# A change to a kernel

A Trainium2 kernel in Tile. Each change is traced through the code before it is run; then its result is given, and at the end why.

## The inputs

From the reference program:

~~~python
kernel_name = 'mk_recurrent_d2_jaxref_r4_bf0de0'
~~~

The reference program's inputs, by name, type and shape:

~~~text
L0_attn_x: float32 [4, 2048, 256]
L0_attn_Wqkv: float32 [768, 256]
L0_attn_Wout: float32 [256, 256]
L0_ffn_weight_fp8: float32 [256, 256]
L0_ffn_bias: float32 [256]
L0_ffn_input_scale: float32 [1]
L0_ffn_weight_scale: float32 [1]
L1_attn_wq: float32 [256, 256]
L1_attn_bq: float32 [256]
L1_attn_wk: float32 [256, 256]
L1_attn_bk: float32 [256]
L1_attn_wv: float32 [256, 256]
L1_attn_bv: float32 [256]
L1_attn_wo: float32 [256, 256]
L1_attn_bo: float32 [256]
L1_ffn_wg: float32 [256, 8]
L1_ffn_w1: float32 [8, 256, 1024]
L1_ffn_b1: float32 [8, 1024]
L1_ffn_w2: float32 [8, 1024, 256]
L1_ffn_b2: float32 [8, 256]
~~~

## The kernel

This version passes the check below. Parts that the changes do not touch are left out, as marked.

~~~python
from contextlib import ExitStack
import numpy as np
import concourse.bass as bass
import concourse.tile as tile
from concourse import mybir
from concourse._compat import with_exitstack
from concourse.masks import make_identity
F32 = mybir.dt.float32
I32 = mybir.dt.int32
BF16 = mybir.dt.bfloat16
F32R = mybir.dt.float32r
AF = mybir.ActivationFunctionType
ALU = mybir.AluOpType
AX = mybir.AxisListType
PSUM = bass.MemoryType.PSUM
DRAM = bass.MemoryType.DRAM
P = 128
B, M, D = 4, 2048, 256
H, HD = 16, 16
NT = B * M // P
TPB = M // P
SEG, DIL = 512, 8
NSEG = B * M // SEG
SPT = SEG // P
KN = SEG // DIL
BLK = 64
E, HID = 8, 1024
CAP = 2 * (B * M // E)
NSLOT = E * CAP
LN_EPS = 1e-5
FP8_MAX = 448.0
SCALE = HD ** -0.5
NEG = -1e30
def bc(ap, shape):
    return ap.to_broadcast(list(shape))
@with_exitstack
def d2_kernel(ctx: ExitStack, tc: tile.TileContext, t: dict):
    nc = tc.nc
    x_d = t["x"].rearrange("b m d -> (b m) d")
    out_d = t["out"].rearrange("b m d -> (b m) d")
    const = ctx.enter_context(tc.tile_pool(name="const", bufs=1))
    dram = ctx.enter_context(tc.tile_pool(name="dram", bufs=1, space=DRAM))
    first = ExitStack()
    ps_sc = first.enter_context(tc.tile_pool(name="ps_sc", bufs=2, space=PSUM))
    ps_mm = first.enter_context(tc.tile_pool(name="ps_mm", bufs=4, space=PSUM))
    def sc_tile():
        return ps_sc.tile([P, 2, 512], F32, tag="sc", name="sc")
    def mm_tile():
        return ps_mm.tile([P, 512], F32, tag="mm", name="mm")
    eout = dram.tile([NSLOT, D], F32, tag="eout", name="eout")
    x1_d = dram.tile([B * M, D], F32, tag="x1_d", name="x1_d")
    xn_d = dram.tile([B * M + 1, D], F32, tag="xn_d", name="xn_d")
    yT_d = dram.tile([NSEG, P, 2, SEG], F32, tag="yT_d", name="yT_d")
    VW = H * (HD + 1) + 15
    xT_d = dram.tile([NSEG, P, 2, SEG], F32, tag="xT_d", name="xT_d")
    qk_d = dram.tile([NSEG, 2, 2, HD, H, SEG], F32, tag="qk_d", name="qk_d")
    nm_d = dram.tile([NSEG, 4, 2, 4 * SEG], F32, tag="nm_d", name="nm_d")
    zm_d = dram.tile([2, 4 * SEG], F32, tag="zm_d", name="zm_d")
    va_d = dram.tile([NSEG, P, SPT, VW], F32, tag="va_d", name="va_d")
    den_d = dram.tile([NSEG, H, SEG], F32, tag="den_d", name="den_d")
    rec_d = dram.tile([NSEG, H, SEG], F32, tag="rec_d", name="rec_d")
# ... lines 62 to 64 left out
    }
    def rows(d, n):
        return d[n * SEG : (n + 1) * SEG, :].rearrange("(a p) d -> p a d", p=P)
    ident = const.tile([P, P], F32, tag="ident", name="ident")
    make_identity(nc, ident)
    nhalf = const.tile([P, NT], F32, tag="nhalf", name="nhalf")
    nc.gpsimd.memset(nhalf, -0.5)
    minus = const.tile([P, SPT], F32, tag="minus", name="minus")
    nc.gpsimd.memset(minus, -1.0)
    gates = const.tile([P, 2, NT], F32, tag="gates", name="gates")
    slot_g = const.tile([P, 2, NT], I32, tag="slot_g", name="slot_g")
    source = const.tile([P, NSLOT // P], I32, tag="source", name="source")
    wqk = const.tile([P, 2, 2 * D], F32, tag="wqk", name="wqk")
    bqk = const.tile([P, 4], F32, tag="bqk", name="bqk")
    pp = ctx.enter_context(tc.tile_pool(name="pp", bufs=2))
    logits = const.tile([P, NT, E], F32, tag="logits", name="logits")
    oh = const.tile([P, 2, NT, E], BF16, tag="oh", name="oh")
    kmax = const.tile([P, 2, NT], F32, tag="kmax", name="kmax")
    erev = const.tile([P, 1, E], F32, tag="erev", name="erev")
    nc.gpsimd.iota(
        erev[:, 0, :], pattern=[[-1, E]], base=E, channel_multiplier=0,
        allow_small_or_imprecise_dtypes=True,
    )
    def choose(pool, tiles):
        n = tiles.stop - tiles.start
        FULL = [P, n, E]
        sm = pool.tile(FULL, F32, tag="sm", name="sm")
        key = pool.tile(FULL, F32, tag="key", name="key")
        red = pool.tile([P, n], F32, tag="red", name="red")
        lg = logits[:, tiles, :]
        nc.vector.tensor_reduce(red, lg, AX.X, ALU.max)
        nc.vector.tensor_tensor(sm, lg, bc(red[:, :, None], FULL), ALU.subtract)
        nc.scalar.activation(sm, sm, AF.Exp)
        yield
        nc.vector.tensor_reduce(red, sm, AX.X, ALU.add)
        nc.vector.reciprocal(red, red)
        yield
        nc.vector.tensor_tensor(sm, sm, bc(red[:, :, None], FULL), ALU.mult)
        for k in range(2):
            top, km, hot = gates[:, k, tiles], kmax[:, k, tiles], oh[:, k, tiles, :]
            nc.vector.tensor_reduce(top, sm, AX.X, ALU.max)
            yield
            nc.vector.tensor_tensor(key, sm, bc(top[:, :, None], FULL), ALU.is_equal)
            nc.vector.tensor_tensor(key, key, bc(erev, FULL), ALU.mult)
            yield
            nc.vector.tensor_reduce(km, key, AX.X, ALU.max)
            nc.vector.tensor_tensor(hot, key, bc(km[:, :, None], FULL), ALU.is_equal)
            yield
            if k == 0:
                nc.vector.scalar_tensor_tensor(
                    sm.rearrange("p t e -> p (t e)"), hot.rearrange("p t e -> p (t e)"),
                    -2.0, sm.rearrange("p t e -> p (t e)"), ALU.mult, ALU.add,
                )
        nc.vector.tensor_tensor(red, gates[:, 0, tiles], gates[:, 1, tiles], ALU.add)
        nc.vector.reciprocal(red, red)
        nc.vector.tensor_tensor(
            gates[:, :, tiles], gates[:, :, tiles], bc(red[:, None, :], [P, 2, n]), ALU.mult
        )
        yield
    def load_wT(pool, ap, tag, n=D):
        w = pool.tile([P, 2, n], F32, tag=tag, name=tag)
        nc.scalar.dma_start(out=w, in_=ap.rearrange("(c p) n -> p c n", p=P))
        return w
    def load_row(pool, ap, tag, n):
        w = pool.tile([P, n], F32, tag=tag, name=tag)
        nc.scalar.dma_start(out=w, in_=ap.partition_broadcast(P))
        return w
    def ln_stats(small, x, mv, rstd):
        st = small.tile([P, SPT, 6], F32, tag="bn", name="bn")
        for a in range(SPT):
            nc.vector.bn_stats(st[:, a, :], x[:, a, :])
            nc.vector.bn_aggr(mv[:, a, :], st[:, a, :])
        ve = small.tile([P, SPT], F32, tag="ve", name="ve")
        nc.vector.tensor_scalar(ve, mv[:, :, 1], LN_EPS, None, ALU.add)
        nc.gpsimd.tensor_tensor(rstd, ve, nhalf[:, :SPT], ALU.pow)
    def normalize(out, x, mean, rstd):
        nc.vector.tensor_scalar(out, x, mean, rstd, ALU.subtract, ALU.mult)
    def project(b, bank, late=True, sub=nc.vector):
        for i in range(4 * b, 4 * b + 4):
            xT = pp.tile([P, 2, SEG], F32, tag="xT", name="xT", bufs=1)
            nc.sync.dma_start(out=xT, in_=xT_d[i])
            tab = pp.tile([P, 2, SEG], F32, tag="tab", name="tab", bufs=1)
            nc.sync.dma_start(out=tab, in_=t["rope"][i % 4])
            yield 0
            for cc in range(4):
                pq = bank()
                for c in range(2):
                    nc.tensor.matmul(
                        pq, lhsT=wqk[:, c, cc * P : (cc + 1) * P], rhs=xT[:, c, :],
                        start=(c == 0), stop=(c == 1),
                    )
                    if c == 0 and late:
                        yield -0.95
                if not late:
                    yield 1.9
                hl = pp.tile([P, 2, SEG], F32, tag="hl", name="hl")
                ra = hl[:, 1, :]
                rb = pp.tile([P, SEG], F32, tag="rb", name="rb", bufs=1)
                halves = ((slice(0, 64), slice(64, P)), (slice(64, P), slice(0, 64)))
                if late:
                    pb = hl[:, 0, :]
                    nc.vector.tensor_scalar(pb, pq, bqk[:, cc : cc + 1], None, ALU.add)
                    nc.vector.tensor_tensor(ra, pb, tab[:, 0, :], ALU.mult)
                    for lo, hi in halves:
                        nc.vector.tensor_tensor(rb[lo, :], pb[hi, :], tab[hi, 1, :], ALU.mult)
                else:
                    nc.vector.scalar_tensor_tensor(
                        ra, pq, bqk[:, cc : cc + 1], tab[:, 0, :], ALU.add, ALU.mult
                    )
                    for lo, hi in halves:
                        nc.vector.scalar_tensor_tensor(
                            rb[lo, :], pq[hi, :], bqk[hi, cc : cc + 1], tab[hi, 1, :],
                            ALU.add, ALU.mult,
                        )
                (nc.vector if late else nc.gpsimd).tensor_tensor(ra, ra, rb, ALU.add)
                nc.scalar.copy(hl[:, 0, :].bitcast(F32R), ra)
                sub.tensor_tensor(ra, ra, hl[:, 0, :], ALU.subtract)
                to = qk_d[i, cc // 2].rearrange("p (s f) (c h) n -> c s h f p n", s=2, c=2)
                for part in range(2):
                    for half in range(2):
                        nc.sync.dma_start(
                            out=to[cc % 2, half, :, :, part],
                            in_=hl[64 * half : 64 * half + 64, part, :],
                        )
                yield 0.95 if late else 0
    with ExitStack() as l0:
        w0 = l0.enter_context(tc.tile_pool(name="w0", bufs=1))
        p2 = l0.enter_context(tc.tile_pool(name="l0p2", bufs=2))
        small = l0.enter_context(tc.tile_pool(name="l0small", bufs=4))
# ... lines 194 to 197 left out
        w8 = w0.tile([P, 2, D], BF16, tag="w8", name="w8")
        zscale = w0.tile([P, 1], F32, tag="zscale", name="zscale")
# ... lines 200 to 204 left out
        inv_isc = w0.tile([P, 1], F32, tag="inv_isc", name="inv_isc")
        def scale_params():
            nc.vector.tensor_copy(w8, w8f)
            nc.vector.tensor_scalar(zscale, wsc, isc, 0.5, ALU.mult, ALU.mult)
            nc.vector.tensor_scalar(bias, bias, 0.5, None, ALU.mult)
        hmask = w0.tile([P, 2], F32, tag="hmask", name="hmask")
        dmask = w0.tile([P, 2], F32, tag="dmask", name="dmask")
        zero = w0.tile([1, D], F32, tag="zero", name="zero")
        nc.gpsimd.memset(zero, 0.0)
        def load_masks():
            nc.sync.dma_start(out=hmask, in_=t["hmask"])
            nc.sync.dma_start(out=dmask, in_=t["dmask"])
            nc.sync.dma_start(out=xn_d[B * M :, :], in_=zero)
            nc.sync.dma_start(
                out=zm_d.rearrange("p (r n) -> (p r) n", n=D)[None],
                in_=bc(zero[:, None, :], [1, 8 * SEG // D, D]),
            )
        sel = w0.tile([P, 2, 32], F32, tag="sel", name="sel")
        nc.vector.memset(sel, 0.0)
        def select():
            for c in range(2):
                nc.vector.tensor_copy(sel[:, c, 2 * c : 2 * c + 2], dmask)
        vas = []
        for i in range(2):
            v_ = w0.tile([P, SPT, VW], F32, tag=f"vas{i}", name=f"vas{i}")
            nc.gpsimd.memset(v_, 1.0)
            vas.append(v_)
        STEPS = 8
        plan = {}
        def at(step, f, *args):
            plan.setdefault(step, []).append((f, args))
        def segment(g):
            t0 = STEPS * g
            v = {}
            def load():
                v["x"] = x = p2.tile([P, SPT, D], F32, tag="x", name="x", bufs=6)
                nc.sync.dma_start(out=x, in_=rows(x_d, g))
            def stats(key):
                mv = small.tile([P, SPT, 2], F32, tag="mv" + key, name="mv")
                rstd = small.tile([P, SPT], F32, tag="rstd" + key, name="rstd")
                ln_stats(small, v["x"], mv, rstd)
                v["mv"], v["rstd"] = mv, rstd
            def norm_x():
                v["xn"] = xn = p2.tile([P, SPT, D], F32, tag="xn", name="xn", bufs=1)
                for a in range(SPT):
                    normalize(
                        xn[:, a, :], v["x"][:, a, :], v["mv"][:, a, 0:1], v["rstd"][:, a : a + 1]
                    )
            def norm1():
                mr = small.tile([P, SPT], F32, tag="mr", name="mr")
                nc.gpsimd.tensor_tensor(mr, v["mv"][:, :, 0], v["rstd"], ALU.mult)
                nc.gpsimd.tensor_tensor(mr, mr, minus[:, :SPT], ALU.mult)
                v["mr"] = mr
            def norm_x1():
                v["x1n"] = xn = p2.tile([P, SPT, D], F32, tag="x1n", name="x1n", bufs=1)
                for a in range(SPT):
                    nc.scalar.activation(
                        xn[:, a, :], v["x"][:, a, :], AF.Identity,
                        scale=v["rstd"][:, a : a + 1], bias=v["mr"][:, a : a + 1],
                    )
            def turn_x(c):
                if c == 0:
                    v["xnT"] = p2.tile([P, 2, SEG], F32, tag="xnT", name="xnT")
                    v["xdil"] = p2.tile([P, 2, 2, KN], F32, tag="xdil", name="xdil")
                    v["xs"] = p2.tile([P, 2, SEG], F32, tag="xs", name="xs")
# ... lines 270 to 276 left out
                for u in range(2):
                    nc.gpsimd.tensor_copy(v["xdil"][:, c, u, :], v["xnT"][:, c, ::DIL])
            def to_fp8(half):
                xs = v["xs"]
                if half == 0:
                    nc.vector.tensor_scalar(xs, xs, FP8_MAX, -FP8_MAX, ALU.min, ALU.max)
                    return
                mag = p2.tile([P, 2, SEG], F32, tag="mag", name="mag", bufs=1)
# ... lines 285 to 289 left out
                v["xq"] = xq = p2.tile([P, 2, SEG], BF16, tag="xq", name="xq", bufs=5)
                nc.gpsimd.tensor_tensor(xq, xs, mag, ALU.subtract)
            def q_proj(ec):
                if ec == 0:
                    v["qT"] = p2.tile([P, 2, SEG], F32, tag="qT", name="qT")
                pq = mm_tile()
                for c in range(2):
                    nc.tensor.matmul(
                        pq, lhsT=wqkv[:, c, ec * P : (ec + 1) * P], rhs=v["xnT"][:, c, :],
                        start=(c == 0), stop=(c == 1),
                    )
                nc.scalar.mul(v["qT"][:, ec, :], pq, SCALE)
            def kv_proj():
# ... lines 303 to 316 left out
                v["kbd"] = kbd = p2.tile([P, 2, 2, KN], F32, tag="kbd", name="kbd")
                v["vbd"] = vbd = p2.tile([P, 8, 2, HD], F32, tag="vbd", name="vbd", bufs=3)
# ... lines 319 to 328 left out
            def scores0(ec):
                scs = [sc_tile(), sc_tile()]
                for pr in (2, 3, 0, 1):
                    r0 = 32 * pr
                    nc.tensor.matmul(
                        scs[pr // 2][:, pr % 2, :],
                        lhsT=v["kbd"][r0 : r0 + 32, ec, :, :].rearrange("p u k -> p (u k)"),
                        rhs=v["qT"][r0 : r0 + 32, ec, :], start=True, stop=True,
                    )
                v["sc", ec] = scs
            def weigh(i):
                scv = v["sc", i // 2][i % 2].rearrange("p u (n m) -> p (u n) m", m=BLK)
                cm = small.tile([P, 2 * SEG // BLK], F32, tag="cm", name="cm")
                nc.vector.tensor_reduce(cm, scv, AX.X, ALU.max)
                w = p2.tile([P, 2, SEG], F32, tag="w", name="w", bufs=6)
                nc.vector.tensor_tensor(
                    w.rearrange("p u (n m) -> p (u n) m", m=BLK), scv,
                    bc(cm[:, :, None], [P, 2 * SEG // BLK, BLK]), ALU.subtract,
                )
                nc.scalar.activation(w, w, AF.Exp)
                v["w", i] = w
            def values(c):
# ... lines 351 to 358 left out
                if c == 0:
                    v["num"] = p2.tile([P, 2, SEG], F32, tag="num", name="num")
# ... lines 361 to 371 left out
                v["dn"] = dn = p2.tile([P, SEG], F32, tag="dn", name="dn")
                nc.scalar.copy(dn, den)
            def store_sums():
                dn = v["dn"]
                to = den_d[g].rearrange("(c t u) n -> c u t n", c=2, u=2)
                for c in range(2):
                    for u in range(2):
                        nc.sync.dma_start(out=to[c, u], in_=dn[2 * c + u :: 32, :])
            def sums(stage):
                if stage == 0:
                    v["dc"] = small.tile([P, 64], F32, tag="dc", name="dc")
# ... lines 383 to 394 left out
                elif stage == 3:
                    v["rec"] = p2.tile([P, 2, SEG], F32, tag="rec", name="rec", bufs=1)
# ... lines 397 to 401 left out
                else:
                    v["yT"] = p2.tile([P, 2, SEG], F32, tag="yT", name="yT", bufs=1)
                    nc.vector.tensor_tensor(v["yT"], v["num"], v["rec"], ALU.mult)
            def outputs(p):
# ... lines 406 to 414 left out
                v["z", p] = z = p2.tile([P, 2, D], F32, tag="z", name="z")
# ... lines 416 to 419 left out
                v["s", p] = s = p2.tile([P, 2, D], F32, tag="s", name="s")
                nc.scalar.copy(s, po.rearrange("p (u d) -> p u d", u=2))
            def squash(p):
                v["th", p] = th = p2.tile([P, 2, D], F32, tag="th", name="th")
                nc.scalar.activation(th, v["z", p], AF.Tanh)
            def gate(p):
                z, s, x = v["z", p], v["s", p], v["x"][:, 2 * p : 2 * p + 2, :]
                nc.vector.scalar_tensor_tensor(z, v["th", p], 1.0, z, ALU.add, ALU.mult)
                nc.gpsimd.tensor_tensor(s, s, z, ALU.mult)
                nc.gpsimd.tensor_tensor(x, x, s, ALU.add)
            def store():
                nc.sync.dma_start(out=rows(x1_d, g), in_=v["x"])
            def turn_x1(p):
                if p == 0:
                    v["x1nT"] = p2.tile([P, 2, SEG], F32, tag="x1nT", name="x1nT", bufs=1)
# ... lines 435 to 445 left out
            def values1(a):
                pv = mm_tile()
                for c in range(2):
                    nc.tensor.matmul(
                        pv[:, : D + E], lhsT=v["x1nT"][:, c, a * P : (a + 1) * P],
                        rhs=wvg[:, c, :], start=(c == 0), stop=(c == 1),
                    )
                nc.scalar.copy(
                    vas[g % 2][:, a, : H * (HD + 1)].rearrange("p (h d) -> p h d", d=HD + 1)[:, :, 0:HD],
                    pv[:, :D].rearrange("p (h d) -> p h d", d=HD),
                )
                nc.scalar.copy(logits[:, g * SPT + a, :], pv[:, D : D + E])
            def store_x1n():
                nc.sync.dma_start(out=rows(xn_d, g), in_=v["x1n"])
            def store1():
                nc.sync.dma_start(out=xT_d[g], in_=v["x1nT"])
                nc.sync.dma_start(out=va_d[g], in_=vas[g % 2])
# ... lines 463 to 501 left out
        EARLY = 14
# ... lines 503 to 514 left out
    w1p = ctx.enter_context(tc.tile_pool(name="w1p", bufs=1))
    wo = load_wT(w1p, t["woT"], "wo")
    bo = load_row(w1p, t["bo"], "bo", D)
    ROWS = 4 * HD + 2
    ps = [[w1p.tile([P, 4, SEG], F32, tag=f"{s_}{n}", name=f"{s_}{n}") for n in range(m)]
# ... lines 520 to 522 left out
    VG = 4 * (HD + 1) + 15
    ps.append([w1p.tile([P, SPT, VG], F32, tag=f"va{n}", name=f"va{n}") for n in range(6)])
    made_qk, made_nm = set(), set()
    class Places:
        def __init__(self, free, load, there, phases=(0, 1)):
            self.free, self.load, self.there = list(free), load, there
            self.want = [
                (b, ph, g, i) for b in range(B) for ph in phases for g in range(4)
                for i in range(4)
            ]
            self.at = {}
        def fetch(self):
            while self.want and self.free and self.there(*self.want[0]):
                key = self.want.pop(0)
                self.at[key] = self.free.pop(0)
                self.load(self.at[key], *key)
        def done(self, *key):
            self.free.append(self.at.pop(key))
            self.fetch()
    def load_k(kT, b, ph, g, i):
        src = qk_d[4 * b + i, 1].rearrange("p d h n -> (p d) h n")[:, 4 * g : 4 * g + 4, :]
        for u in range(2):
            nc.sync.dma_start(out=kT[32 * u : 32 * u + 32, :, :], in_=src)
    def load_q(qT, b, ph, g, i):
        for n in range(4):
            nc.sync.dma_start(
                out=qT[HD * n : HD * n + HD, :, :],
                in_=qk_d[4 * b + i, 0, n // 2, :, 4 * g : 4 * g + 4, :],
            )
        nm = nm_d[4 * b + i, g] if ph else zm_d
        nc.sync.dma_start(out=qT[4 * HD : ROWS, :, :], in_=nm.rearrange("p (h n) -> p h n", h=4))
    def load_v(va, b, ph, g, i):
        h0 = 4 * g * (HD + 1)
        nc.sync.dma_start(out=va, in_=va_d[4 * b + i, :, :, h0 : h0 + VG])
# ... lines 557 to 562 left out
    def fetch():
        ks.fetch()
        qs.fetch()
# ... lines 566 to 569 left out
    exp_pool = exs.enter_context(tc.tile_pool(name="ex", bufs=2))
    exp_w = [None] * 4
    def load_w1(e):
        w1 = exp_pool.tile([P, 2, HID], F32, tag="w1", name="w1", bufs=1)
        nc.sync.dma_start(out=w1, in_=t["w1"][e].rearrange("(c p) n -> p c n", p=P))
        b1 = exp_pool.tile([P, 8], F32, tag="b1", name="b1")
        nc.sync.dma_start(out=b1, in_=t["b1"][e])
        exp_w[:2] = w1, b1
    def load_w2(e):
        w2 = exp_pool.tile([P, 8, D], F32, tag="w2", name="w2", bufs=1)
        nc.sync.dma_start(out=w2, in_=t["w2"][e].rearrange("(c p) n -> p c n", p=P))
        b2 = exp_pool.tile([P, D], F32, tag="b2", name="b2", bufs=1)
        nc.sync.dma_start(out=b2, in_=t["b2"][e].partition_broadcast(P))
        exp_w[2:] = w2, b2
    load_w1(0)
    load_w2(0)
    with ExitStack() as rt:
        rp = rt.enter_context(tc.tile_pool(name="route", bufs=1))
        KJ = 2 * NT
        def rtile(shape, tag):
            return rp.tile(shape, F32, tag=tag, name=tag)
# ... lines 591 to 602 left out
        ones = rp.tile([P, P], BF16, tag="ones", name="ones")
        nc.gpsimd.memset(ones, 1.0)
        tri = rp.tile([P, P], BF16, tag="tri", name="tri")
# ... lines 606 to 609 left out
        for _ in choose(rp, slice(EARLY * SPT, NT)):
# ... lines 611 to 620 left out
        ahead = rp.tile([P, KJ, E], BF16, tag="ahead", name="ahead")
# ... lines 622 to 626 left out
        spotf = spot.rearrange("p j e -> p (j e)")
        for half in range(2):
            cols = slice(half * 512, (half + 1) * 512)
            pw = mm_tile()
            nc.tensor.matmul(pw, lhsT=tri, rhs=ohf[:, cols], start=True, stop=False)
            nc.tensor.matmul(pw, lhsT=ones, rhs=aheadf[:, cols], start=False, stop=True)
            nc.vector.tensor_tensor(spotf[:, cols], pw, ohf[:, cols], ALU.mult)
        loc = rtile([P, KJ], "loc")
        nc.vector.tensor_reduce(loc, spot, AX.X, ALU.add)
        base = rtile([P, KJ], "base")
        nc.vector.tensor_scalar(
            base, kmax.rearrange("p k t -> p (k t)"), -float(CAP), float(E * CAP), ALU.mult, ALU.add
        )
        valid = rtile([P, KJ], "valid")
        nc.vector.tensor_scalar(valid, loc, float(CAP), None, ALU.is_lt)
        loc_i = rp.tile([P, KJ], I32, tag="loc_i", name="loc_i")
        nc.vector.tensor_copy(loc_i, loc)
        nc.vector.tensor_scalar(loc, loc, float(CAP - 1), None, ALU.min)
        nc.vector.tensor_tensor(base, base, loc, ALU.add)
        nc.vector.tensor_copy(slot_g.rearrange("p k t -> p (k t)"), base)
        gf = gates.rearrange("p k t -> p (k t)")
        nc.vector.scalar_tensor_tensor(gf, gf, 0.5, valid, ALU.mult, ALU.mult)
        part = rp.tile([P, 2, KJ], I32, tag="part", name="part")
        nc.vector.tensor_scalar(part[:, 0, :], loc_i, P - 1, None, ALU.bitwise_and)
        nc.vector.tensor_scalar(part[:, 1, :], loc_i, 7, None, ALU.logical_shift_right)
        rowcol = rtile([P, 2, KJ], "rowcol")
        nc.vector.tensor_copy(rowcol, part)
        minus_row = rtile([P, KJ], "minus_row")
        nc.vector.tensor_scalar(minus_row, rowcol[:, 0, :], -1.0, None, ALU.mult)
        CT = CAP // P
# ... lines 657 to 665 left out
        NB = 8
        for j0 in range(0, KJ, NB):
            at_col = rp.tile([P, NB, P], F32, tag="at_col", name="at_col", bufs=3)
# ... lines 669 to 673 left out
            at_row = rp.tile([P, NB, P], F32, tag="at_row", name="at_row", bufs=3)
            if j0 // NB % 2:
# ... lines 676 to 680 left out
                nc.scalar.activation(at_row, at_row, AF.Relu, scale=-1.0, bias=one)
            else:
                nc.vector.tensor_tensor(
                    at_row, bc(along_f[:, None, :], [P, NB, P]),
# ... lines 685 to 695 left out
        )
        nc.vector.tensor_tensor(src, src, ps[:, :P], ALU.add)
        nc.vector.tensor_scalar(source, src, -1.0, None, ALU.add)
    with tc.tile_pool(name="bvp", bufs=1) as bvp:
        bvc = bvp.tile([P, 2], F32, tag="bvc", name="bvc")
        nc.scalar.dma_start(out=bvc, in_=t["bv"].rearrange("(c p) -> p c", p=P))
        bvr = bvp.tile([P, 2, P], F32, tag="bvr", name="bvr")
        nc.scalar.copy(bvr, bc(bvc[:, :, None], [P, 2, P]))
        pb = mm_tile()
        for c in range(2):
            nc.tensor.matmul(
                pb[:, :D], lhsT=bvr[:, c, :], rhs=wo[:, c, :], start=(c == 0), stop=(c == 1)
            )
        nc.vector.tensor_tensor(bo, bo, pb[:, :D], ALU.add)
    first.close()
    ps_s = ctx.enter_context(tc.tile_pool(name="ps_s", bufs=3, space=PSUM))
    ps_m = ctx.enter_context(tc.tile_pool(name="ps_m", bufs=2, space=PSUM))
    def pair_tile():
        return ps_s.tile([P, 2, 512], F32, tag="sp", name="sp")
    def one_tile():
        return ps_m.tile([P, 512], F32, tag="so", name="so")
    def projected(b):
        chunks = 0
        for cost in project(b, one_tile):
            if cost > 0:
                chunks += 1
                if chunks % 4 == 0:
                    made_qk.add((b, chunks // 4 - 1))
                    fetch()
            yield cost
    def scores(w, h, lhsT, rhs):
        sp = pair_tile()
        for u in range(2):
            nc.tensor.matmul(
                sp[:, u, :w], lhsT=lhsT[:ROWS, h + u, :].bitcast(F32R),
                rhs=rhs[:ROWS, h + u, :].bitcast(F32R), start=True, stop=True,
            )
        return sp
    class Plan:
        HOP = 0.2
        def __init__(self):
            self.t = dict(PE=0.0, DVE=0.0, ACT=0.0, POOL=0.0)
            self.free, self.turn = [0.0] * 3, 0
        def on(self, engine, cost, after=None):
            start = (self.t["PE"] if after is None else after) + self.HOP
            self.t[engine] = max(self.t[engine], start) + cost
            return self.t[engine]
        def stall(self):
            return self.free[self.turn] + self.HOP - self.t["PE"]
        def scores(self, w):
            self.t["PE"] += max(0.0, self.stall()) + 2 * (0.03 + w / 2400)
            slot, self.turn = self.turn, (self.turn + 1) % 3
            return slot
    plan2 = Plan()
    def maxima(b, feed):
        later, did = [], 0.0
        def turn():
            nonlocal later
            now = [f for k, f in later if k <= 0]
            later = [(k - 1, f) for k, f in later if k > 0]
            for f in now:
                f()
        rows_ = [(q, r) for q in range(4) for r in range(SPT)]
        mps, dgs = {}, {}
        for g, (qb, r) in ((g, x) for g in range(4) for x in rows_):
            qT = qs.at[b, 0, g, qb]
            if r == 0:
                mps[qb] = mrow.tile([P, 4, SPT, 5], F32, tag="mp", name="mp", bufs=3)
            mp = mps[qb]
            if r % 2 == 0:
                dgs[qb] = mrow.tile([P, 4, 2, P], F32, tag="dg", name="dg")
            dg = dgs[qb]
            for kc in (qb, *range(qb)):
                w = SEG if kc < qb else (r + 1) * P
                kT = ks.at[b, 0, g, kc]
                for p in range(2):
                    feed(plan2.stall(), did / MAX_T)
                    did += 1.24 if kc < qb else 0.3 + (r > 0) * (0.17 + 0.267 * r)
                    slot = plan2.scores(w)
                    sp = scores(w, 2 * p, qT[:, :, r * P : (r + 1) * P], kT[:, :, :w])
                    hs = slice(2 * p, 2 * p + 2)
                    if kc < qb:
                        nc.vector.tensor_reduce(mp[:, hs, r, kc], sp, AX.X, ALU.max)
                        plan2.free[slot] = plan2.on("DVE", 1.24)
                        continue
                    nc.scalar.copy(dg[:, hs, r % 2, :], sp[:, :, r * P : w])
                    plan2.free[slot] = masked = plan2.on("ACT", 0.4)
# ... lines 783 to 787 left out
                if kc == qb:
                    nc.gpsimd.affine_select(
                        out=dg[:, :, r % 2, :], in_=dg[:, :, r % 2, :],
                        compare_op=ALU.is_ge, fill=NEG, base=0,
# ... lines 792 to 795 left out
            if r % 2:
                def diagonal(mp=mp, dg=dg, r=r, qb=qb, masked=masked):
                    nc.vector.tensor_reduce(mp[:, :, r - 1 : r + 1, qb], dg, AX.X, ALU.max)
                    plan2.on("DVE", 1.24, masked)
                later.append((1, diagonal))
            if r < SPT - 1:
                continue
            qs.done(b, 0, g, qb)
            if qb == 3:
                for kc in range(4):
                    ks.done(b, 0, g, kc)
            nm = mrow.tile([P, 4, SPT], F32, tag="nm", name="nm", bufs=3)
            def whole(nm=nm, mp=mp, qb=qb):
                for rs, n in ((slice(0, 1), qb + 1), (slice(1, SPT), qb + 2)):
                    nc.vector.tensor_reduce(
                        nm[:, :, rs], mp[:, :, rs, :n], AX.X, ALU.max, negate=True
                    )
                    plan2.on("DVE", 0.15, 0.0)
            def spread(nm=nm, g=g, qb=qb):
                tp = one_tile()
                nc.tensor.transpose(tp[:16, :P], nm.rearrange("p h r -> p (h r)"), ident)
                nT = mrow.tile([16, 2, P], F32, tag="nT", name="nT")
                nc.scalar.copy(nT[:, 0, :].bitcast(F32R), tp[:16, :P])
                nc.vector.tensor_tensor(nT[:, 1, :], tp[:16, :P], nT[:, 0, :], ALU.subtract)
                nc.sync.dma_start(
                    out=nm_d[4 * b + qb, g].rearrange("p (x n) -> x p n", n=P), in_=nT
                )
                plan2.t["PE"] += 0.2
                made_nm.add((b, g, qb))
                fetch()
            later.append((2, whole))
            later.append((5, spread))
        while later:
            turn()
            feed(1.0, 1.0)
    def out_rows(yT, rp, s, then=lambda: None):
        po = one_tile()
        for u in range(2):
            a = 2 * rp + u
            for c in range(2):
                nc.tensor.matmul(
                    po[:, u * D : (u + 1) * D], lhsT=yT[:, c, a * P : (a + 1) * P],
                    rhs=wo[:, c, :], start=(c == 0), stop=(c == 1),
                )
                if (u, c) != (1, 1):
                    yield -0.48
        nc.vector.tensor_tensor(
            s, po.rearrange("p (u d) -> p u d", u=2), bc(bo[:, None, :], [P, 2, D]), ALU.add
        )
        then()
        yield 0.48
    def attend(pool, b, ytile, whole):
# ... lines 848 to 854 left out
        def weights(g, qb, kt):
            qT, kT = qs.at[b, 1, g, qb], ks.at[b, 1, g, kt // 4]
            c0 = max(0, kt - 4 * qb) * P
            pt = pool.tile([P, 4, SEG], F32, tag="pt", name="pt", bufs=4)
# ... lines 859 to 877 left out
        def values(g, qb, kt):
# ... lines 879 to 893 left out
            if last:
                avq = pool.tile([P, SEG // 32, 32], F32, tag="avq", name="avq", bufs=1)
                nc.vector.transpose(avq.rearrange("p n d -> p (n d)"), av)
                den = pool.tile([P, SEG // 32], F32, tag="den", name="den")
                nc.vector.reciprocal(den, avq[:, :, HD])
                if g % 2 == 0:
                    yq[qb] = pool.tile(
# ... lines 901 to 906 left out
                if g % 2:
# ... lines 908 to 910 left out
                    whole(qb, g // 2)
        for d in range(0, len(items) + 4, 2):
            for i in (d - 4, d - 3):
                if 0 <= i < len(items):
                    values(*items[i])
            for i in (d, d + 1):
                if i < len(items):
                    yield weights(*items[i])
    in_attend = [False]
    def experts(pool):
        per = CAP // 512
        def load_slots(n):
            xd = pool.tile([P, 4, D], F32, tag="xd", name="xd", bufs=1)
            for a in range(4):
                nc.gpsimd.indirect_dma_start(
                    out=xd[:, a, :], out_offset=None, in_=xn_d[:, :],
                    in_offset=bass.IndirectOffsetOnAxis(ap=source[:, 4 * n + a : 4 * n + a + 1], axis=0),
                )
            return xd
        def turn(xd):
            xT = pool.tile([P, 2, 512], F32, tag="xTe", name="xTe", bufs=1)
            for c in range(2):
# ... lines 933 to 937 left out
                if in_attend[0]:
                    nc.vector.tensor_copy(xT[:, c, :], tp)
                else:
                    nc.scalar.copy(xT[:, c, :], tp)
                    plan2.on("ACT", 0.6)
                yield 0.55
            return xT
        blocks = range(E * per)
        xd = load_slots(blocks[0])
        yield 0
        xT = yield from turn(xd)
        xd = load_slots(blocks[1])
        for n in blocks:
            w1, b1, w2, b2 = exp_w
            hT = pool.tile([P, 8, 512], F32, tag="hT", name="hT", bufs=1)
            for hc in range(8):
                ph = one_tile()
                for c in range(2):
# ... lines 956 to 959 left out
                    if c == 0:
                        yield -0.95
                if in_attend[0]:
                    nc.vector.tensor_scalar(
                        hT[:, hc, :], ph, b1[:, hc : hc + 1], 0.0, ALU.add, ALU.max
                    )
                else:
                    nc.scalar.activation(hT[:, hc, :], ph, AF.Relu, bias=b1[:, hc : hc + 1])
                    plan2.on("ACT", 0.7)
                yield 0.95
            new = (n + 1) % per == 0 and n + 1 in blocks
            if new:
                load_w1((n + 1) // per)
            ot = pool.tile([P, 4, D], F32, tag="ot", name="ot", bufs=1)
            for ap in range(2):
                po = one_tile()
                for u in range(2):
                    a = 2 * ap + u
                    for hc in range(8):
                        nc.tensor.matmul(
# ... lines 980 to 982 left out
                        if (u, hc) != (1, 7):
                            yield -0.48
                nc.vector.tensor_tensor(
                    ot[:, 2 * ap : 2 * ap + 2, :], po.rearrange("p (u d) -> p u d", u=2),
                    bc(b2[:, None, :], [P, 2, D]), ALU.add,
                )
                plan2.on("DVE", 0.7)
                yield 0.48
                if ap == 0 and n + 1 in blocks:
                    xT = yield from turn(xd)
                    if n + 2 in blocks:
                        xd = load_slots(n + 2)
            nc.sync.dma_start(out=rows(eout, n), in_=ot)
            if new:
                load_w2((n + 1) // per)
    def finish(pool, done):
        old = list(range(4 * (B - 1)))
        last = [4 * (B - 1) + qb for qb in range(4)]
        order = [*old, *last]
        tiles = [(n, a) for n in order for a in range(SPT)]
        got, yTs = [], {}
        def gather():
            if len(got) == len(tiles):
                return
            n, a = tiles[len(got)]
            T = n * SPT + a
            os_ = []
            for k in range(2):
                o = pool.tile([P, D], F32, tag=f"o{k}", name=f"o{k}", bufs=3)
                nc.gpsimd.indirect_dma_start(
                    out=o[:, :], out_offset=None, in_=eout[:, :],
                    in_offset=bass.IndirectOffsetOnAxis(ap=slot_g[:, k, T : T + 1], axis=0),
                )
                os_.append(o)
            got.append(os_)
        def load_y():
            if old:
                n = old.pop(0)
                yTs[n] = pool.tile([P, 2, SEG], F32, tag="fy", name="fy")
                nc.sync.dma_start(out=yTs[n], in_=yT_d[n])
        load_y()
        gather()
        gather()
        for i, n in enumerate(order):
            x1 = pool.tile([P, SPT, D], F32, tag="fx", name="fx", bufs=1)
            nc.sync.dma_start(out=x1, in_=rows(x1_d, n))
            yT = yTs.pop(n, None)
            ss = []
            if yT is not None:
                load_y()
            z = pool.tile([P, SPT, D], F32, tag="fz", name="fz")
            for a in range(SPT):
                T = n * SPT + a
                gather()
                os_ = got[SPT * i + a]
                nc.vector.tensor_scalar(z[:, a, :], os_[0], gates[:, 0, T : T + 1], None, ALU.mult)
                nc.vector.scalar_tensor_tensor(
                    z[:, a, :], os_[1], gates[:, 1, T : T + 1], z[:, a, :], ALU.mult, ALU.add
                )
                if yT is None:
                    yield 0.96
                    continue
                if a % 2 == 0:
                    ss.append(pool.tile([P, 2, D], F32, tag="fs", name="fs"))
                    part = out_rows(yT, a // 2, ss[-1])
                for _ in range(2):
                    yield next(part)
            th = pool.tile([P, SPT, D], F32, tag="th", name="th", bufs=1)
            nc.scalar.activation(th, z, AF.Tanh)
            yield 0
            nc.vector.scalar_tensor_tensor(z, th, 1.0, z, ALU.add, ALU.mult)
            for rp in range(2):
                half = slice(2 * rp, 2 * rp + 2)
                if yT is None:
                    while (n % 4, rp) not in done:
                        yield 1e-6
                    sh = done.pop((n % 4, rp))
                else:
                    sh = ss[rp]
                nc.vector.tensor_tensor(z[:, half, :], z[:, half, :], sh, ALU.mult)
            yield 0
            nc.vector.tensor_tensor(z, z, x1, ALU.add)
            nc.sync.dma_start(out=rows(out_d, n), in_=z)
    ticks = [0]
    class Side:
        def __init__(self, gen, total, pause=0):
            self.gen, self.total, self.pause = gen, total, pause
            self.went, self.over, self.held = 0.0, False, False
            self.rest = 0
        def step(self):
            cost = next(self.gen, None)
            if cost is None:
                self.over, self.held = True, False
                return
            self.went += abs(cost)
            self.held = cost < 0
            if cost == 0:
                self.rest = ticks[0] + self.pause
            plan2.t["PE"] += 1.05 * abs(cost)
        def close(self):
            while self.held:
                self.step()
        def lag(self, share):
            late = self.total * share - self.went
            return 0.0 if self.over or self.rest > ticks[0] else late
        def drain(self):
            while not self.over:
                self.step()
    class Due(Side):
        def __init__(self):
            super().__init__(self.run(), 0.0)
            self.queue = []
        def run(self):
            while True:
                yield from self.queue.pop(0)
        def lag(self, share):
            return 1e9 if self.queue else 0.0
        def drain(self):
            while self.held or self.queue:
                self.step()
    def along(main, total, sides):
        done = 0.0
        for cost in main:
            done += cost
            ticks[0] += 1
            at = min(1.0, done / total)
            left = True
            while left:
                late = [(x.lag(a + (b_ - a) * at), x) for x, a, b_ in sides]
                side = next((x for _, x in late if x.held), None)
                if side is None or max(v for v, _ in late) <= 0:
                    lag, side = max(late, key=lambda lx: lx[0])
                    if lag <= 0:
                        break
                before = side.went
                side.step()
                left = side.went == before
    MAX_T = 16 * (6 * 2.48 + 4 * 0.6 + 3 * 0.34 + 6 * 0.53)
    ATT_T = sum(4 * (4 * qb * 2.1 + 2.1 * 2.5) for qb in range(4))
    PRJ_T = 16 * 1.9
    EXP_T = E * (CAP // 512) * (1.1 + 16 * 0.95 + 32 * 0.48)
    IN_A = 0.055
    IN_M = (1.0 - (B - 1) * IN_A) / B
    order = {mybir.EngineType.PE, mybir.EngineType.DVE, mybir.EngineType.Activation, mybir.EngineType.Pool}
    with tc.manual_schedule(engines=order):
        with exs:
            mrow = exs.enter_context(tc.tile_pool(name="mrow", bufs=2))
            at = exs.enter_context(tc.tile_pool(name="at0", bufs=2))
# ... lines 1131 to 1133 left out
            def feed(us, share):
                if plan2.t["PE"] < 8.0:
                    return
                until = plan2.t["PE"] + us - 0.3
                while not exp.over and plan2.t["PE"] < until and exp.lag(at_e + IN_M * share) > -2.0:
                    exp.step()
            for b in range(B):
                at_e = b * (IN_M + IN_A)
                maxima(b, feed)
                if b + 1 == B:
                    exp.close()
                    due.drain()
                    break
                prj = Side(projected(b + 1), PRJ_T, 4)
                chunk = {}
                def ytile(qb, c):
                    chunk[qb, c] = mrow.tile([P, SEG], F32, tag="yT", name="yT")
                    return chunk[qb, c]
                def keep(qb, c, b=b):
                    nc.sync.dma_start(out=yT_d[4 * b + qb, :, c, :], in_=chunk.pop((qb, c)))
                in_attend[0] = True
                along(
                    attend(at, b, ytile, keep), ATT_T,
                    [
                        (due, 0.0, 0.0), (exp, exp.went / exp.total, at_e + IN_M + IN_A),
                        (prj, 0.0, 1.15),
                    ],
                )
                exp.close()
                prj.drain()
                in_attend[0] = False
            exp.drain()
        at = ctx.enter_context(tc.tile_pool(name="at", bufs=2))
        fp = ctx.enter_context(tc.tile_pool(name="fp", bufs=2))
        done = {}
        yTs = [at.tile([P, 2, SEG], F32, tag=f"yT{qb}", name="yT", bufs=1) for qb in range(4)]
        def project_out(qb, c):
            if c == 0:
                return
            for rp in range(2):
                s = fp.tile([P, 2, D], F32, tag="s", name="s", bufs=5)
                there = lambda key=(qb, rp), s=s: done.update({key: s})
                due.queue.append(out_rows(yTs[qb], rp, s, there))
        fin = Side(finish(fp, done), NSEG * 3.84)
        along(attend(at, B - 1, lambda qb, c: yTs[qb][:, c, :], project_out), ATT_T, [(due, 0.0, 0.0), (fin, 0.0, 1.0)])
        due.drain()
        fin.drain()
def _rope_table():
    f = np.float32
    inv = (f(1) / np.power(f(10000), np.arange(0, HD, 2, dtype=f) / f(HD))).astype(f)
    ang = (np.arange(M, dtype=f)[:, None] * inv).astype(f)
    cos, sin = (np.tile(g(ang).T.astype(f), (16, 1)) for g in (np.cos, np.sin))
    sin[64:] *= -1
    tab = np.stack([cos, sin], axis=1)
    return tab.reshape(P, 2, M // SEG, SEG).transpose(2, 0, 1, 3)
def kernel(**inputs):
    import concourse.bacc as bacc
    from concourse.bass_utils import run_bass_kernel_spmd as run
    a = {k: np.asarray(v) for k, v in inputs.items()}
    row = np.arange(P)
    cols = np.arange(4 * P).reshape(4, 8, HD // 2, 2).transpose(0, 3, 1, 2).reshape(-1)
    turned = np.arange(D).reshape(2, 2, 4, HD).transpose(0, 2, 1, 3).reshape(-1)
    arrays = {
# ... lines 1197 to 1202 left out
        "w_scale": a["L0_ffn_weight_scale"],
        "wqkT": np.concatenate([a["L1_attn_wq"].T, a["L1_attn_wk"].T], axis=1)[:, cols],
        "wvg": np.concatenate([a["L1_attn_wv"].T, a["L1_ffn_wg"]], axis=1),
        "woT": a["L1_attn_wo"].T[turned],
        "bqk": np.concatenate([a["L1_attn_bq"], a["L1_attn_bk"]])[cols].reshape(4, P).T,
# ... lines 1208 to 1213 left out
        "rope": _rope_table(),
        "hmask": np.stack([(row // HD) % 2 == u for u in range(2)], axis=1).astype(np.float32),
        "dmask": np.stack([row // KN == u for u in range(2)], axis=1).astype(np.float32),
    }
    arrays = {f"in_{k}_dram": np.ascontiguousarray(v) for k, v in arrays.items()}
    nc = bacc.Bacc("TRN2", target_bir_lowering=False, num_devices=1)
    aps = {}
    for name, v in arrays.items():
        dt = mybir.dt.from_np(v.dtype)
        aps[name[3:-5]] = nc.dram_tensor(name, v.shape, dt, kind="ExternalInput").ap()
    aps["out"] = nc.dram_tensor("out_0_dram", (B, M, D), F32, kind="ExternalOutput").ap()
# ... lines 1225 to 1229 left out
~~~

## The check

Each version is built for the chip and then run in the instruction-level simulator with its race detector on. The run must end, and the outputs must be finite and agree with the reference within bounds. A version can fail by a data race, a semaphore race, a deadlock, NaN or inf, wrong values, a read of memory that it has not written, or a refusal by the build. The simulator fills memory that was never written with NaN and refuses most reads of bytes that still belong to an earlier tile. Tile gives a tile its slot at its first write; tiles of one tag take their slots in the order in which the code first writes them, while other ready work may be reordered; a deadlock over slots is found when the kernel is built.

## Change 1, to the kernel above

~~~diff
--- before.py
+++ after.py
@@ -139,6 +139,7 @@
         nc.gpsimd.tensor_tensor(rstd, ve, nhalf[:, :SPT], ALU.pow)
     def normalize(out, x, mean, rstd):
         nc.vector.tensor_scalar(out, x, mean, rstd, ALU.subtract, ALU.mult)
+    NEXT = 1e-3
     def project(b, bank, late=True, sub=nc.vector):
         for i in range(4 * b, 4 * b + 4):
             xT = pp.tile([P, 2, SEG], F32, tag="xT", name="xT", bufs=1)
@@ -177,7 +178,11 @@
                             ALU.add, ALU.mult,
                         )
                 (nc.vector if late else nc.gpsimd).tensor_tensor(ra, ra, rb, ALU.add)
+                if late:
+                    yield NEXT
                 nc.scalar.copy(hl[:, 0, :].bitcast(F32R), ra)
+                if late:
+                    yield NEXT
                 sub.tensor_tensor(ra, ra, hl[:, 0, :], ALU.subtract)
                 to = qk_d[i, cc // 2].rearrange("p (s f) (c h) n -> c s h f p n", s=2, c=2)
                 for part in range(2):
@@ -717,7 +722,7 @@
     def projected(b):
         chunks = 0
         for cost in project(b, one_tile):
-            if cost > 0:
+            if cost > NEXT:
                 chunks += 1
                 if chunks % 4 == 0:
                     made_qk.add((b, chunks // 4 - 1))
@@ -1002,27 +1007,24 @@
         tiles = [(n, a) for n in order for a in range(SPT)]
         got, yTs = [], {}
         def gather():
-            if len(got) == len(tiles):
+            if len(got) == 2 * len(tiles):
                 return
-            n, a = tiles[len(got)]
+            (n, a), k = tiles[len(got) // 2], len(got) % 2
             T = n * SPT + a
-            os_ = []
-            for k in range(2):
-                o = pool.tile([P, D], F32, tag=f"o{k}", name=f"o{k}", bufs=3)
-                nc.gpsimd.indirect_dma_start(
-                    out=o[:, :], out_offset=None, in_=eout[:, :],
-                    in_offset=bass.IndirectOffsetOnAxis(ap=slot_g[:, k, T : T + 1], axis=0),
-                )
-                os_.append(o)
-            got.append(os_)
+            o = pool.tile([P, D], F32, tag=f"o{k}", name=f"o{k}", bufs=3)
+            nc.gpsimd.indirect_dma_start(
+                out=o[:, :], out_offset=None, in_=eout[:, :],
+                in_offset=bass.IndirectOffsetOnAxis(ap=slot_g[:, k, T : T + 1], axis=0),
+            )
+            got.append(o)
         def load_y():
             if old:
                 n = old.pop(0)
                 yTs[n] = pool.tile([P, 2, SEG], F32, tag="fy", name="fy")
                 nc.sync.dma_start(out=yTs[n], in_=yT_d[n])
         load_y()
-        gather()
-        gather()
+        for _ in range(4):
+            gather()
         for i, n in enumerate(order):
             x1 = pool.tile([P, SPT, D], F32, tag="fx", name="fx", bufs=1)
             nc.sync.dma_start(out=x1, in_=rows(x1_d, n))
@@ -1034,34 +1036,44 @@
             for a in range(SPT):
                 T = n * SPT + a
                 gather()
-                os_ = got[SPT * i + a]
+                os_ = got[2 * (SPT * i + a) :][:2]
                 nc.vector.tensor_scalar(z[:, a, :], os_[0], gates[:, 0, T : T + 1], None, ALU.mult)
                 nc.vector.scalar_tensor_tensor(
                     z[:, a, :], os_[1], gates[:, 1, T : T + 1], z[:, a, :], ALU.mult, ALU.add
                 )
                 if yT is None:
+                    gather()
                     yield 0.96
                     continue
                 if a % 2 == 0:
                     ss.append(pool.tile([P, 2, D], F32, tag="fs", name="fs"))
                     part = out_rows(yT, a // 2, ss[-1])
-                for _ in range(2):
+                for k in range(2):
                     yield next(part)
+                    if k == 0:
+                        gather()
+            if yT is not None:
+                yield NEXT
             th = pool.tile([P, SPT, D], F32, tag="th", name="th", bufs=1)
             nc.scalar.activation(th, z, AF.Tanh)
-            yield 0
-            nc.vector.scalar_tensor_tensor(z, th, 1.0, z, ALU.add, ALU.mult)
+            yield 0 if yT is None else NEXT
             for rp in range(2):
                 half = slice(2 * rp, 2 * rp + 2)
+                nc.vector.scalar_tensor_tensor(
+                    z[:, half, :], th[:, half, :], 1.0, z[:, half, :], ALU.add, ALU.mult
+                )
                 if yT is None:
                     while (n % 4, rp) not in done:
                         yield 1e-6
                     sh = done.pop((n % 4, rp))
                 else:
                     sh = ss[rp]
+                if yT is not None:
+                    yield NEXT
                 nc.vector.tensor_tensor(z[:, half, :], z[:, half, :], sh, ALU.mult)
-            yield 0
-            nc.vector.tensor_tensor(z, z, x1, ALU.add)
+                nc.vector.tensor_tensor(z[:, half, :], z[:, half, :], x1[:, half, :], ALU.add)
+                if yT is not None:
+                    yield NEXT
             nc.sync.dma_start(out=rows(out_d, n), in_=z)
     ticks = [0]
     class Side:
@@ -1078,6 +1090,8 @@
             self.held = cost < 0
             if cost == 0:
                 self.rest = ticks[0] + self.pause
+            elif abs(cost) <= NEXT:
+                self.rest = ticks[0] + 1
             plan2.t["PE"] += 1.05 * abs(cost)
         def close(self):
             while self.held:
@@ -1116,7 +1130,7 @@
                         break
                 before = side.went
                 side.step()
-                left = side.went == before
+                left = side.went - before <= NEXT
     MAX_T = 16 * (6 * 2.48 + 4 * 0.6 + 3 * 0.34 + 6 * 0.53)
     ATT_T = sum(4 * (4 * qb * 2.1 + 2.1 * 2.5) for qb in range(4))
     PRJ_T = 16 * 1.9
~~~

### Trace

**Step 1. The hunks in order.**
1. `NEXT = 1e-3` is a new name in `d2_kernel`, before `project`.
2. `project`, late path: two `yield NEXT`, between the add into `ra`, the ACT copy into `hl[:, 0, :]` and the subtract. Tags `hl`, `rb`.
3. `projected`: chunk test becomes `cost > NEXT`.
4. `gather` issues one indirect DMA per call (tags `o0`, `o1`, bufs=3). `got` is now flat, and four calls go ahead.
5. `finish`: new indices into `got`, a second `gather()` per `a`, tail work on `z` split by halves, `yield 0` replaced by `NEXT` yields in the `yT` branch. Tags `fz`, `fs`, `fx`, `th`, and `s` read through `done`.
6. `Side.step`: `abs(cost) <= NEXT` sets `self.rest = ticks[0] + 1`.
7. `along`: `left = side.went - before <= NEXT`.

**Step 2. Name and chunk count.** `NEXT` is assigned before any generator runs, and methods of `Side` see it as a variable of the enclosing function. A late chunk yields -0.95, NEXT, NEXT, 0.95. Only 0.95 exceeds NEXT, so `chunks % 4` still fires after the stores to `qk_d` are written in the code. Closed by `if cost > NEXT:`.

**Step 3. Does a pause in `project` leave a PSUM bank or slot occupied?** The late path reads `pq` into `pb` before the first NEXT, and `rb` is last read by the add before it. Of the chunk's own tiles, what stays live is `hl`, with two slots, and the next `hl` comes from the same generator after this one's last DMA is written. The ACT copy waits for an earlier DVE add, and the DVE subtract for that earlier copy. No cycle arises here.

**Step 4. Gather indices and slots.** Four calls up front give o0/o1 of tiles 0 and 1. At tile 0, the first call makes o0 of tile 2 in the third slot; `got[0:][:2]` gives o0, o1 of tile 0. The second call makes o1 of tile 2. At tile 30, `len(got)` on entry is 64; the call makes o0 of tile 32, in the slot of tile 29, already read. At tile 63, `len(got)` is 128, so `gather` returns, and `got[126:][:2]` is complete. Each branch makes exactly two calls per `a`. No slot is claimed before its last reader is written.

**Step 5. Halved arithmetic.** Each half becomes (th+1)*z, then times `sh`, then plus `x1[:, half, :]`; shapes are [P, 2, D] in SBUF on DVE. Values match the old ones, and `out=rows(out_d, n)` follows both halves. `ss[0]` and `ss[1]` are the two `fs` slots, read before the next segment makes new ones.

**Step 6. Can the 1e-6 wait spin for ever in `along`?** Now 1e-6 <= NEXT leaves `left` true, but `rest = ticks[0] + 1` makes `lag` return 0.0, and `if lag <= 0: break` ends the tick. There is no endless loop in Python. The same two lines, however, set how many steps `fin` gets.

**Step 7. How many ticks does `fin` need?** A tick is one item from `main`. A step of 0.48 gives `left` false, so the tick ends. A NEXT step sets `rest` past this tick, so `fin` does nothing more until the following one. Hence `fin` takes at most one nonzero step per tick.
An old segment used to yield eight steps of 0.48 in size (two per `a`), plus zero steps that rode along free: 8 ticks. Now it also yields NEXT once before `th`, once after the Tanh, and two per half: six. That is 14 ticks. With B = 4, `old` has 12 segments: 96 ticks before, 168 now.

**Step 8. How many ticks does `attend` offer?** The list `items` is left out. `yield weights(*items[i])` is one tick per (g, qb, kt). The printed `ATT_T` counts, for each of four g, 4·qb full pieces and 2.5 for the diagonal, which is 4 pieces of 512, 384, 256 and 128 columns; `c0 = max(0, kt - 4 * qb) * P` agrees. That is 4(qb+1) items: 4 + 8 + 12 + 16 = 40 per g, 160 in all. So 168 > 160, before any tick is lost to `due`, which takes up to four per `out_rows`, 24 in all for the six queued before the last yield of `attend`. Formerly 96 + 16 + 24 = 136 fitted.

**Step 9. Who waits for `fin` to reach the last segments?** `project_out` makes `s` with `tag="s", bufs=5`, two per qb, eight in total. Each is written on DVE in `out_rows`, and read only in `finish` when `yT is None`, by `sh = done.pop((n % 4, rp))`, which belongs to segments 12 to 15. The sixth `s` takes the slot of the first, so the read of the first must be written before the write of the sixth.
Old timing: with g outermost, as `Places.want` lists it, the third qb of g=3 ends near item 144, and its `s` writes come in the ticks just after; `fin` was then aiming at about 0.9 × 61.44 = 55 units, past 49.92, where segment 12 ends. The first `s` was read in time.
New timing: at tick 160 at best, `fin` is still in its twelfth old segment (11·14 = 154), and with ticks given to `due` it is earlier. It has popped nothing from `done`.

**Step 10. Does the order of qb, or the drain, rescue it?** After `along`, `due.drain()` comes before `fin.drain()`, so all eight `s` writes precede every read of an `s` whatever the item order. The first five fill the slots; the sixth needs the first released.

**Step 11. Could DVE run the later read first?** Everything sits in `tc.manual_schedule(engines=order)`, and `order` holds DVE, so the traced order is evidently the DVE order. VectorE's queue is strict FIFO, as the Trainium skill states. The sixth add in `out_rows` waits for a slot freed by a `tensor_tensor` behind it on the same queue. The wait cannot be met.

**Step 12. The other `along`.** `prj` now needs four ticks per chunk and competes with `exp`, but `prj.drain()` and `exp.drain()` finish the rest, and nothing in those calls waits for a slot from a late side. `due` is empty there.

**Step 13. Weighing.** Indices, arithmetic and slots of `o0`, `o1`, `hl` and `fs` hold. The fault is the pacing: `fin` falls behind, so the sixth `s` is written ahead of the first one's reader. It rests on the 160-item count, inferred from `ATT_T`. The forecast is a slot deadlock found when the kernel is built.

Verdict before the run: it deadlocks (chance of passing: 14 in 100).

### Result

The version deadlocked.

~~~text
DeadlockException: Deadlock detected!
Tile fy_26594 (needed by I-26595, InstDMACopy from kernel.py::1024) is waiting for a slot of tag 'fy' (without tag= or offset=, a tile's tag is its name) of pool 'fp' (bufs=2); all of that tag's slots are held by fy_25732, fy_26274.
Tile fx_26592 (needed by I-26593, InstDMACopy from kernel.py::1030) is waiting for a slot of tag 'fx' (without tag= or offset=, a tile's tag is its name) of pool 'fp' (bufs=1); all of that tag's slots are held by fx_26272.
Tile s_26315 (needed by I-26466, InstTensorTensor from kernel.py::847) is waiting for a slot of tag 's' (without tag= or offset=, a tile's tag is its name) of pool 'fp' (bufs=5); all of that tag's slots are held by s_25977, s_25978, s_26110, s_26111, s_26314.
Tile o0_26524 (needed by I-26527, InstDMACopy from kernel.py::1015) is waiting for a slot of tag 'o0' (without tag= or offset=, a tile's tag is its name) of pool 'fp' (bufs=3); all of that tag's slots are held by o0_26277, o0_26325, o0_26484.
Tile so_26491 (needed by I-26492, InstMatmult from kernel.py::841) is waiting for a slot of tag 'so' (without tag= or offset=, a tile's tag is its name) of pool 'ps_m' (bufs=2); all of that tag's slots are held by so_26348, so_26425.
If the tiles on a line above must be live at the same time, raise bufs= for their tag or give some of them another tag.
  line 1239, in kernel: with tile.TileContext(nc) as tc:
~~~

## Trying a fix

Steps 7 to 11 already found this fault. In the message, `s_26315`, needed by the `InstTensorTensor` at line 847, is the sixth `s` of a tag with `bufs=5`, behind five holders. The waits on `fy`, `fx`, `o0` and `so` follow from it. The lost ticks of `fin` are what needs mending.

~~~diff
--- before.py
+++ after.py
@@ -1078,4 +1078,5 @@
     ticks = [0]
     class Side:
+        near, far, soft = 1e9, 1e9, 0
         def __init__(self, gen, total, pause=0):
             self.gen, self.total, self.pause = gen, total, pause
@@ -1091,6 +1092,8 @@
             if cost == 0:
                 self.rest = ticks[0] + self.pause
-            elif abs(cost) <= NEXT:
+            elif abs(cost) < NEXT:
                 self.rest = ticks[0] + 1
+            elif abs(cost) == NEXT:
+                self.soft = ticks[0] + 1
             plan2.t["PE"] += 1.05 * abs(cost)
         def close(self):
@@ -1099,5 +1102,7 @@
         def lag(self, share):
             late = self.total * share - self.went
-            return 0.0 if self.over or self.rest > ticks[0] else late
+            if self.over or self.rest > ticks[0]:
+                return 0.0
+            return 0.0 if self.soft > ticks[0] and late <= self.far else late
         def drain(self):
             while not self.over:
@@ -1130,6 +1135,7 @@
                         break
                 before = side.went
+                was = next(v for v, x in late if x is side)
                 side.step()
-                left = side.went - before <= NEXT
+                left = side.went - before <= NEXT or was > side.near
     MAX_T = 16 * (6 * 2.48 + 4 * 0.6 + 3 * 0.34 + 6 * 0.53)
     ATT_T = sum(4 * (4 * qb * 2.1 + 2.1 * 2.5) for qb in range(4))
@@ -1190,4 +1196,5 @@
                 due.queue.append(out_rows(yTs[qb], rp, s, there))
         fin = Side(finish(fp, done), NSEG * 3.84)
+        fin.near, fin.far = 0.5, 3.0
         along(attend(at, B - 1, lambda qb, c: yTs[qb][:, c, :], project_out), ATT_T, [(due, 0.0, 0.0), (fin, 0.0, 1.0)])
         due.drain()
~~~

A late `fin` may take several steps per tick and skips the `NEXT` rests once more than 3 units behind, so after `due` has used its ticks it catches up and reads the first `s` before the sixth is written. The 1e-6 wait still rests, so no endless loop arises. No tile grows. The risks are the left-out order of `items` and the few ticks between the second and third pair of `out_rows`; the count leaves some margin there. Chance of passing: 85 in 100.

The patched version passed the check.

The run confirms that the build finishes and the outputs agree; the patched version was not run on a chip. The patch cures the fault by restoring the order of reads and writes of `s`. It gives up some `NEXT` pauses, those met when `fin` is more than 3 units behind. No run tested `near` and `far` apart, so neither is proven needed. `s` keeps `bufs=5` for eight tiles, so it still rests on pacing.

## Why change 1 failed

A slot is free for a later tile once the last use of the earlier one is done, and where that use and the later write are on one strict FIFO queue whose order is fixed, as here under the manual schedule, the use must stand ahead of the write. The FIFO rule is the Trainium skill's for VectorE; `tc.manual_schedule` appears to keep the traced order. Before the change the `yield 0` steps of `finish` cost no tick. Change 1 put six `NEXT` yields into each old segment instead, and each cost `fin` a tick, so the first `s` was still unread when the sixth was written. Only the pacing had made five slots enough for eight tiles.

On a chip. The build stops while the instructions are being ordered, so no program exists and nothing reaches a chip.

The trace in hindsight. Steps 7 to 11 decided the case, and they hold. `load_y` at segment j fetches j + 1, at most 11, so the segment that opens with the waiting `fx` is at most index 10 and the one before it at most 9, within step 9's bound. Step 8's 160 items and step 9's item order rest on the left-out part of `attend`. Step 11's traced DVE order was an inference, which the result supports. The patched version passed with `bufs=5` unchanged and only the pacing mended, so no second fault was hidden behind the first.

To carry over. When yields are added to a generator paced against another under a manual schedule, count its steps per trip times trips against the ticks offered, and check that each tile of a small-`bufs` tag is still read before a later tile that needs its slot is written on the same in-order queue.
